# A change to a kernel

A Trainium2 kernel in Tile. Each change is traced through the code before it is run; then its result is given, and at the end why.

## The inputs

From the reference program:

~~~python
kernel_name = 'mk_adaln_ffn_d1_seqx_r2_9d275b'
~~~

The reference program's inputs, by name, type and shape:

~~~text
x: float32 [16, 512, 512]
fside_16xSxS_0: float32 [16, 512, 512]
cond_64: float32 [16, 64]
mask_BxS_bk0: bool [16, 512]
L0_cond_g_in: float32 [512]
L0_cond_null_attn_bias: float32 [16]
L0_cond_Wq: float32 [512, 1024]
L0_cond_Wkv: float32 [512, 128]
L0_cond_Wo: float32 [1024, 512]
L0_cond_g_out: float32 [512]
L0_ffn_norm_weight: float32 [512]
L0_ffn_router_weight: float32 [16, 512]
L0_ffn_router_bias: float32 [16]
L0_ffn_fc1_weight: float32 [16, 2048, 512]
L0_ffn_fc1_bias: float32 [16, 2048]
L0_ffn_fc2_weight: float32 [16, 512, 2048]
L0_ffn_fc2_bias: float32 [16, 512]
~~~

## The kernel

This version passes the check below. Parts that the changes do not touch are left out, as marked.

~~~python
from contextlib import ExitStack
import concourse.bass as bass
import concourse.tile as tile
from concourse import mybir
from concourse.masks import make_identity
from concourse._compat import with_exitstack
F32 = mybir.dt.float32
BF16 = mybir.dt.bfloat16
F16 = mybir.dt.float16
I32 = mybir.dt.int32
U8 = mybir.dt.uint8
AF = mybir.ActivationFunctionType
ALU = mybir.AluOpType
AX = mybir.AxisListType
PSUM = bass.MemoryType.PSUM
DRAM = bass.MemoryType.DRAM
P = 128
EPS = 1e-5
BIG = float(2.0**100)
@with_exitstack
def tile_adaln_ffn(
    ctx: ExitStack,
# ... lines 23 to 41 left out
):
    nc = tc.nc
    B, N, D = x.shape
    H = 2 * bias.shape[0]
    DH = null_kv.shape[1]
    E, _, F = fc1.shape
    NT = B * N
    TT = NT // P
    CAP = NT // E
    DC = D // P
    FC = F // P
    QB = N // P
    HP = H // 2
    NC = P // E
    CR = TT // NC
    G = CAP // P
# ... lines 58 to 61 left out
    SW = off[-1] + ext[-1]
    PB = 3 * (QB - 1) + QB
    toff = [sum(QB - k for k in range(kb)) for kb in range(QB)]
    TB = SW // P
    SQ = 32
    SN = P // SQ
    x_t = x.rearrange("b n d -> (b n) d")
    out_t = out.rearrange("b n d -> (b n) d")
    dram = ctx.enter_context(tc.tile_pool(name="dram", bufs=1, space=DRAM))
    table = dram.tile([NT, D], F32, name="table")
    gtab = dram.tile([NT, E], F32, name="gtab")
    ctab = dram.tile([E * TT, P], F32, name="ctab")
    causal = dram.tile([HP, P, 2, SW], F32, name="causal")
    keep = ctx.enter_context(tc.tile_pool(name="keep", bufs=1))
    ident = keep.tile([P, P], F32, name="ident")
    make_identity(nc, ident)
    lt = keep.tile([P, E, TT], F32, name="lt")
    ones = keep.tile([P, P], F32, name="ones")
    nc.vector.memset(ones, 1.0)
    same = keep.tile([P, P], F32, name="same")
# ... lines 82 to 90 left out
    ahead_of = keep.tile([P, P], F32, name="ahead_of")
# ... lines 92 to 95 left out
    same16 = keep.tile([P, P], F16, name="same16")
    nc.vector.tensor_copy(same16, same)
    ahead16 = keep.tile([P, P], F16, name="ahead16")
    nc.vector.tensor_copy(ahead16, ahead_of)
    bits = keep.tile([P, 31], I32, name="bits")
# ... lines 101 to 103 left out
        def __init__(self, engine):
            self.engine = engine
        def __getattr__(self, name):
            made = getattr(self.engine, name)
            return lambda *args, **kwargs: tc.keep_in_program_order(made(*args, **kwargs))
    te, ve, se, ge = [Pinned(a) for a in (nc.tensor, nc.vector, nc.scalar, nc.gpsimd)]
    with ExitStack() as st:
        const = st.enter_context(tc.tile_pool(name="const", bufs=1))
        work = st.enter_context(tc.tile_pool(name="work", bufs=2))
        xnp = st.enter_context(tc.tile_pool(name="xnp", bufs=QB))
        small = st.enter_context(tc.tile_pool(name="small", bufs=4))
        seq = st.enter_context(tc.tile_pool(name="seq", bufs=2))
        biasp = st.enter_context(tc.tile_pool(name="biasp", bufs=2))
        probs = st.enter_context(tc.tile_pool(name="probs", bufs=2))
        probd = st.enter_context(tc.tile_pool(name="probd", bufs=1))
        probt = st.enter_context(tc.tile_pool(name="probt", bufs=2))
        qap = st.enter_context(tc.tile_pool(name="qap", bufs=2))
        outp = st.enter_context(tc.tile_pool(name="outp", bufs=2 * HP - 2))
        ps_s = st.enter_context(tc.tile_pool(name="ps_s", bufs=4, space=PSUM))
        ps_t = st.enter_context(tc.tile_pool(name="ps_t", bufs=1, space=PSUM))
        ps_m = st.enter_context(tc.tile_pool(name="ps_m", bufs=3, space=PSUM))
        wkv_c = wkv.rearrange("(c p) n -> p c n", p=P)
        wvk_sb = const.tile([P, DC, 2 * DH], F32, name="wvk_sb")
        g_in_sb = const.tile([P, DC], F32, name="g_in_sb")
        wq_sb = const.tile([P, DC, H * DH], F32, name="wq_sb")
        nb_sb = const.tile([P, H], F32, name="nb_sb")
        nn_sb = const.tile([P, H], F32, name="nn_sb")
        vk_col = const.tile([P, 1], F32, name="vk_col")
        nv_col = const.tile([P, 1], F32, name="nv_col")
        wo_sb = const.tile([P, HP, D], F32, name="wo_sb")
        g_out_sb = const.tile([P, D], F32, name="g_out_sb")
        nw_sb = const.tile([P, D], F32, name="nw_sb")
        rw_sb = const.tile([P, DC, E], F32, name="rw_sb")
        rb_sb = const.tile([P, E], F32, name="rb_sb")
# ... lines 138 to 158 left out
        mhalf = const.tile([P, 1], F32, name="mhalf")
        nc.vector.memset(mhalf, -0.5)
        one_sb = const.tile([P, P], BF16, name="one_sb")
# ... lines 162 to 165 left out
        for i in range(2):
            km = const.tile([P, N], BF16, name=f"km{i}")
            nc.vector.memset(km, 0.0)
            kms.append(km)
        class Norm:
            def __init__(self, tag):
                self.tag = tag
            def column(self, name, n=1):
                return small.tile([P, n], F32, name=f"{self.tag}_{name}", tag=f"{self.tag}_{name}")
            def inv_sqrt(self, src, mul):
                t = self.column("t")
                ve.tensor_scalar(t, src, mul, EPS, ALU.mult, ALU.add)
                r = self.column("r")
                ge.tensor_tensor(r, t, mhalf, ALU.pow)
                return r
            def measure(self, src):
                self.src = src
                s6 = self.column("s6", nc.vector.BN_STATS_DIM)
                ve.bn_stats(s6, src)
                self.mv = self.column("mv", nc.vector.BN_AGGR_DIM)
                ve.bn_aggr(self.mv, s6)
                self.r = self.inv_sqrt(self.mv[:, 1:2], 1.0)
            def apply(self, dst):
                ve.tensor_scalar(dst, self.src, self.mv[:, 0:1], self.r, ALU.subtract, ALU.mult)
        def load_bias(p):
            bt = biasp.tile([P, 2, SW], F32, name=f"bias_{p}", tag="bias")
# ... lines 192 to 203 left out
        class Sequence:
            def __init__(self, b):
                self.b = b
                self.xts, self.xns, self.ots, self.xfs, self.zs, self.zps = {}, {}, [], {}, {}, {}
            def load(self, t):
                b = self.b
                rows = slice(b * N + t * P, b * N + (t + 1) * P)
                xt = work.tile([P, D], F32, name=f"x_{b}_{t}", tag="x")
                nc.sync.dma_start(out=xt, in_=x_t[rows, :])
                nc.sync.dma_start(out=out_t[rows, :], in_=xt)
                self.xts[t] = xt
            def turn(self, t):
                if t == 0:
                    self.xnt = seq.tile([P, DC, N], F32, name=f"xnt_{self.b}", tag="xnt")
                tp = ps_t.tile([P, DC, P], F32, name=f"xtp_{self.b}_{t}", tag="t")
                for c in range(DC):
                    te.transpose(tp[:, c, :], self.xns[t][:, c * P : (c + 1) * P], ident)
                ve.tensor_tensor(
                    self.xnt[:, :, t * P : (t + 1) * P], tp,
                    g_in_sb.unsqueeze(2).to_broadcast([P, DC, P]), ALU.mult,
                )
            def mask(self):
                m8 = small.tile([DH + 1, N], U8, name=f"m8_{self.b}", tag="m8", bufs=1)
                self.km = kms[self.b % 2]
                for r in (0, DH):
                    nc.sync.dma_start(out=m8[r : r + 1, :], in_=mask[self.b : self.b + 1, :])
                for r in (0, DH):
                    ve.tensor_scalar(
                        self.km[r : r + 1, :], m8[r : r + 1, :], BIG, -BIG, ALU.mult, ALU.add
                    )
            def keys_values(self, i):
                if i == 0:
                    self.ka = seq.tile([P, N], F32, name=f"ka_{self.b}", tag="ka")
                    self.vt = seq.tile([DH, N], F32, name=f"vt_{self.b}", tag="vt")
                toks = slice(i * N // 2, (i + 1) * N // 2)
                kp = ps_m.tile([P, N // 2], F32, name=f"kp_{self.b}_{i}", tag="m")
# ... lines 240 to 246 left out
            def turn_values(self):
                tp = ps_t.tile([P, QB, DH], F32, name=f"vtp_{self.b}", tag="t")
                for t in range(QB):
                    te.transpose(tp[:, t, :], self.vt[:, t * P : (t + 1) * P], ident[:DH, :DH])
                self.vp = seq.tile([P, QB, DH], F32, name=f"vp_{self.b}", tag="vp")
                se.copy(self.vp, tp)
            def project(self, t, i):
                b = self.b
                if i == 0:
                    self.zs[t] = work.tile([P, D], F32, name=f"z_{b}_{t}", tag="z")
                cols = slice(i * D // 2, (i + 1) * D // 2)
                op = ps_m.tile([P, D // 2], F32, name=f"op_{b}_{t}_{i}", tag="m")
# ... lines 259 to 266 left out
            def project_part(self, t, cs):
                b = self.b
                op = ps_m.tile([P, D], F32, name=f"opp_{b}_{t}_{cs[0]}", tag="m")
# ... lines 270 to 274 left out
                if cs[0] == 0:
                    self.zps[t] = xnp.tile([P, D], F32, name=f"zp_{b}_{t}", tag="xn")
# ... lines 277 to 280 left out
            def turn_router(self, t):
                b = self.b
                xf = self.xfs.pop(t)
                self.rp = ps_m.tile([P, DC, P], F32, name=f"xfp_{b}_{t}", tag="m")
                for c in range(DC):
                    te.transpose(self.rp[:, c, :], xf[:, c * P : (c + 1) * P], ident)
                self.xft = work.tile([P, DC, P], F32, name=f"xft_{b}_{t}", tag="xft")
                se.copy(self.xft, self.rp)
            def logits(self, t):
                lp = self.rp[:, 0, :E]
                for c in range(DC):
                    te.matmul(
                        lp, self.xft[:, c, :], rw_sb[:, c, :], start=(c == 0), stop=(c == DC - 1)
                    )
                ve.tensor_tensor(lt[:, :, self.b * QB + t], lp, rb_sb, ALU.add)
        class InNorm:
            def __init__(self, sq, t):
                self.sq, self.t, self.norm = sq, t, Norm("ln")
            def a(self):
                self.norm.measure(self.sq.xts.pop(self.t))
            def b(self):
                xn = xnp.tile([P, D], F32, name=f"xn_{self.sq.b}_{self.t}", tag="xn")
                self.norm.apply(xn)
                self.sq.xns[self.t] = xn
            def c(self):
                pass
            d = root = c
        class OutNorm:
            def __init__(self, sq, t):
                self.sq, self.t, self.norm = sq, t, Norm("lo")
            def a(self):
                self.z = self.sq.zs.pop(self.t)
                self.norm.measure(self.z)
            def b(self, tail=False):
                self.norm.apply(self.z)
                (ve if tail else ge).tensor_tensor(self.z, self.z, g_out_sb, ALU.mult)
            def c(self):
                sq, t = self.sq, self.t
                self.xf = work.tile([P, D], F32, name=f"xf_{sq.b}_{t}", tag="xf")
                self.ss = small.tile([P, 1], F32, name=f"ss_{sq.b}_{t}", tag="ss")
                se.activation(self.xf, self.z, AF.Square, accum_out=self.ss)
            def root(self):
                self.rr = Norm("rms").inv_sqrt(self.ss, 1.0 / D)
            def d(self):
                sq, t = self.sq, self.t
                ve.scalar_tensor_tensor(self.xf, self.z, self.rr, nw_sb, ALU.mult, ALU.mult)
                row = sq.b * N + t * P
                nc.sync.dma_start(out=table[row : row + P, :], in_=self.xf)
                sq.xfs[t] = self.xf
        class Pair:
            def __init__(self, sq, hp):
                self.sq, self.hp = sq, hp
                self.name = f"{sq.b}_{hp}"
                self.sps = {}
            def queries(self):
                qp = ps_m.tile([P, N], F32, name=f"qp_{self.name}", tag="m")
                for c in range(DC):
                    te.matmul(
                        qp, wq_sb[:, c, self.hp * P : (self.hp + 1) * P], self.sq.xnt[:, c, :],
                        start=(c == 0), stop=(c == DC - 1),
                    )
                    if c == DC // 2 - 1:
                        yield
                self.qa = qap.tile([P, N], F32, name=f"qa_{self.name}", tag="qa")
                se.activation(self.qa, qp, AF.Copy, scale=scale)
            def scores(self, *blocks):
                sq = self.sq
                sps = [
                    ps_s.tile([P, N], F32, name=f"sp_{self.name}_{j}_{blocks[0]}", tag="s")
# ... lines 350 to 367 left out
            def reduce(self, q, bias_t):
                if q == QB - 1:
                    self.pt = probs.tile([P, 2, PB, P], F32, name=f"p_{self.name}", tag="p")
                    self.nm = small.tile([P, 2, QB], F32, name=f"nm_{self.name}", tag="nm")
                    self.sm = small.tile([P, 2, QB], F32, name=f"sm_{self.name}", tag="sm")
                def blocks(a):
                    return a.rearrange("p (k c) -> p k c", c=P)
# ... lines 375 to 382 left out
            def row(self, j, q):
                return self.pt[:, j, q : q + 3 * q + 1 : 3, :]
            def exps(self, q):
                for j in range(2):
                    cols = self.row(j, q)
                    se.activation(
                        cols, cols, AF.Exp, bias=self.nm[:, j, q : q + 1], scale=-1.0,
                        accum_out=self.sm[:, j, q : q + 1],
                    )
            def sums(self):
                hp = self.hp
                ne = small.tile([P, 2, QB], F32, name=f"ne_{self.name}", tag="ne")
                ve.tensor_tensor(
                    ne, self.nm, nb_sb[:, 2 * hp : 2 * hp + 2].unsqueeze(2).to_broadcast([P, 2, QB]),
                    ALU.add,
                )
                se.activation(ne, ne, AF.Exp)
                ve.tensor_tensor(self.sm, self.sm, ne, ALU.add)
                self.rs = small.tile([P, 2, QB], F32, name=f"rs_{self.name}", tag="rs")
                ve.reciprocal(self.rs, self.sm)
            def normalize(self, *qs):
                for q in qs:
                    for j in range(2):
                        cols, r = self.row(j, q), self.rs[:, j, q : q + 1]
                        if q > 0:
                            se.activation(cols, cols, AF.Copy, scale=r)
                        else:
                            ve.tensor_scalar_mul(cols, cols, r)
            def turn(self):
                self.squares = probd.tile([P, SN, 2, TB, SQ], F32, name=f"sq_{self.name}", tag="sq")
                for at, to, n in ((0, 0, 7), (8, 7, 2), (12, 9, 1)):
                    for j in range(2):
                        ve.transpose(
                            self.squares[:, :, j, to : to + n, :].rearrange("p b n i -> p n b i"),
                            self.pt[:, j, at : at + n, :].rearrange("p n (b i) -> p n b i", i=SQ),
                        )
                self.ptt = probt.tile([P, SN, 2, TB, SQ], F32, name=f"pt_{self.name}", tag="pt")
            def move(self, engine, some):
                for i in some:
                    a, b = divmod(i, SN)
                    engine.dma_start(
                        out=self.ptt[b * SQ : (b + 1) * SQ, a],
                        in_=self.squares[a * SQ : (a + 1) * SQ, b],
                    )
            def turn_last(self):
                self.ptt = probt.tile([P, SN, 2, TB, SQ], F32, name=f"pt_{self.name}", tag="pt")
                for j in range(2):
                    for i, kbs in enumerate(((0,), (1,), (2, 3))):
                        todo = [(kb, q) for kb in kbs for q in range(kb, QB)]
                        pool, tag = ((ps_t, "t"), (ps_s, "s"))[i % 2]
                        tp = pool.tile([P, len(todo), P], F32, name=f"tp_{j}_{i}", tag=tag)
# ... lines 434 to 442 left out
            def attend(self):
                ap = ps_m.tile([P, N], F32, name=f"ap_{self.name}", tag="m")
# ... lines 445 to 453 left out
                ot = outp.tile([P, N], F32, name=f"ot_{self.name}", tag="ot")
                se.activation(ot, ap, AF.Identity, bias=nv_col)
                self.sq.ots.append(ot)
        def steps(*parts):
            for part in parts:
                if hasattr(part, "__next__"):
                    yield from part
                else:
                    part()
                yield
        def some(todo, n=None):
            while n is None or n > 0:
                if next(todo, todo) is todo:
                    return
                n = None if n is None else n - 1
        seqs = {b: Sequence(b) for b in range(B)}
        end = B - 1
        halves, norms, routes, first, ins, loads = {}, {}, {}, {}, {}, {}
# ... lines 472 to 497 left out
        for p, tiles in ins.items():
# ... lines 499 to 520 left out
        now, behind, turned, late = None, None, None, ()
# ... lines 522 to 592 left out
        ve, se, ge = nc.vector, nc.scalar, nc.gpsimd
# ... lines 594 to 604 left out
    wp1 = ctx.enter_context(tc.tile_pool(name="wp1", bufs=4))
    wp2 = ctx.enter_context(tc.tile_pool(name="wp2", bufs=4))
    w2t = ctx.enter_context(tc.tile_pool(name="w2t", bufs=1))
    rt = ctx.enter_context(tc.tile_pool(name="rt", bufs=1))
    FQ = 4
    FW = F // 2 // FQ
    def weights(e):
        w1, w2 = [], []
        for i in range(FQ):
            w = wp1.tile([P, DC, 2, FW], F32, name=f"w1_{e}_{i}", tag="w1")
            for h in range(2):
                at = h * F // 2 + i * FW
                nc.sync.dma_start(
                    out=w[:, :, h, :], in_=fc1[e, :, at : at + FW].rearrange("(c p) f -> p c f", p=P)
                )
            w1.append(w)
        for i in range(FQ):
            w = wp2.tile([P, 2, FW // P, D], F32, name=f"w2_{e}_{i}", tag="w2")
            for h in range(2):
                at = h * F // 2 + i * FW
                nc.sync.dma_start(
                    out=w[:, h], in_=fc2[e, at : at + FW, :].rearrange("(c p) d -> p c d", p=P)
                )
            w2.append(w)
        return w1, w2
    blk = rt.tile([P, E, G], F32, name="blk")
    ridx = rt.tile([P, E, G], I32, name="ridx")
    slot = rt.tile([P, G], F32, name="slot")
    nc.gpsimd.iota(slot, pattern=[[P, G]], base=0, channel_multiplier=1,
                   allow_small_or_imprecise_dtypes=True)
    e64 = rt.tile([P, E, G], F32, name="e64")
    nc.gpsimd.iota(e64, pattern=[[TT, E], [0, G]], base=0, channel_multiplier=0,
                   allow_small_or_imprecise_dtypes=True)
    b1_sb = rt.tile([P, E, FC], F32, name="b1_sb")
    nc.sync.dma_start(out=b1_sb, in_=fc1_b.rearrange("p (e c) -> p e c", e=E))
    sel = w2t.tile([P, CR, P], F32, name="sel", tag="t2")
    gate = w2t.tile([P, E, TT], F32, name="gate", tag="t3")
    first = weights(0)
    xg_p = ctx.enter_context(tc.tile_pool(name="xg_p", bufs=1))
    sp = ctx.enter_context(tc.tile_pool(name="sp", bufs=2))
    hid = ctx.enter_context(tc.tile_pool(name="hid", bufs=FC // 2))
    yp = ctx.enter_context(tc.tile_pool(name="yp", bufs=3))
    te, ve, ge = [Pinned(a) for a in (nc.tensor, nc.vector, nc.gpsimd)]
    def find(e):
        cg = sp.tile([P, G, P], F32, name=f"cg_{e}", tag="cg", bufs=1)
        for g in range(G):
            ge.indirect_dma_start(
                out=cg[:, g, :], out_offset=None, in_=ctab[:, :],
                in_offset=bass.IndirectOffsetOnAxis(ap=ridx[:, e, g : g + 1], axis=0),
            )
        return cg
    def fetch(e, cg):
        ve.tensor_tensor(cg, cg, slot.unsqueeze(2).to_broadcast([P, G, P]), ALU.is_le)
        wi = sp.tile([P, G], F32, name=f"wi_{e}", tag="wi")
        ve.tensor_reduce(wi, cg, AX.X, ALU.add)
        tok = sp.tile([P, G], I32, name=f"tok_{e}", tag="tok", bufs=3)
        ve.scalar_tensor_tensor(tok, blk[:, e, :], float(P), wi, ALU.mult, ALU.add)
        xg = xg_p.tile([P, G, D], F32, name=f"xg_{e}", tag="xg")
        for g in range(G):
            ge.indirect_dma_start(
                out=xg[:, g, :], out_offset=None, in_=table[:, :],
                in_offset=bass.IndirectOffsetOnAxis(ap=tok[:, g : g + 1], axis=0),
            )
        return tok, xg
    with ExitStack() as st:
        big = st.enter_context(tc.tile_pool(name="big", bufs=1))
        sm = st.enter_context(tc.tile_pool(name="sm", bufs=2))
        ps_c = st.enter_context(tc.tile_pool(name="ps_c", bufs=2, space=PSUM))
        ps_w = st.enter_context(tc.tile_pool(name="ps_w", bufs=2, space=PSUM))
        CN = CR * P
        l2 = big.tile([P, CR, P], F32, name="l2")
        lt_v = lt.rearrange("p e (c r) -> p (e c) r", r=CR)
        for i in range(CR // 4):
            tp = ps_w.tile([P, 4, P], F32, name=f"ltp_{i}", tag="w")
# ... lines 679 to 685 left out
        def count(flags, than, op, red):
            nc.vector.tensor_scalar(flags, l2, than, None, op, ALU.add, accum_out=red)
        gt = sel.rearrange("p r i -> p (r i)")
        cand = None
        for k in range(31, -1, -1):
            red = sm.tile([P, 1], F16, name=f"red_{k}", tag="red")
            count(gt, 0.0 if cand is None else cand.bitcast(F32), ALU.is_ge, red)
            cnt = ps_c.tile([P, 1], F32, name=f"cnt_{k}", tag="cnt")
            nc.tensor.matmul(cnt, same16, red, start=True, stop=True)
            nxt = sm.tile([P, 1], I32, name=f"cand_{k}", tag="cand", bufs=3)
# ... lines 696 to 698 left out
            else:
                if k > 0:
                    up = sm.tile([P, 1], I32, name=f"up_{k}", tag="up")
# ... lines 702 to 704 left out
                back = sm.tile([P, 1], I32, name=f"back_{k}", tag="back")
# ... lines 706 to 711 left out
        eq = big.tile([P, CN], F32, name="eq")
        red2 = sm.tile([P, 2], F16, name="red2")
        count(gt, thr, ALU.is_gt, red2[:, 0:1])
        count(eq, thr, ALU.is_equal, red2[:, 1:2])
        offp = ps_c.tile([P, 3], F32, name="offp", tag="offp", bufs=1)
        nc.tensor.matmul(offp[:, 0:2], ahead16, red2, start=True, stop=True)
        nc.tensor.matmul(offp[:, 2:3], same16, red2[:, 0:1], start=True, stop=True)
        offs = sm.tile([P, 2], F32, name="offs")
        nc.vector.tensor_copy(offs, offp[:, 0:2])
        room = sm.tile([P, 1], F32, name="room")
# ... lines 722 to 725 left out
        s_eq = big.tile([P, CN], F32, name="s_eq")
        ve.tensor_tensor_scan(s_eq, one_v, eq, 0.0, ALU.mult, ALU.add)
        upto = big.tile([P, CR, P], F32, name="upto")
# ... lines 729 to 735 left out
        def tile_ends(es):
# ... lines 737 to 742 left out
            ends = ps_w.tile([P, n, TT], F32, name=f"ends_{es.start}", tag="w")
# ... lines 744 to 748 left out
        def slot_tiles(e, ends):
            flags = hid.tile([P, G, TT], F32, name=f"flags_{e}", tag="h")
            ve.tensor_tensor(
                flags, ends.unsqueeze(1).to_broadcast([P, G, TT]),
                slot.unsqueeze(2).to_broadcast([P, G, TT]), ALU.is_le,
            )
            ve.tensor_reduce(blk[:, e, :], flags, AX.X, ALU.add)
            ve.tensor_tensor(ridx[:, e, :], blk[:, e, :], e64[:, e, :], ALU.add)
        slot_tiles(0, tile_ends(slice(0, 1))[:, 0, :])
        cg = find(0)
        groups = []
        for es in (slice(1, E // 2), slice(E // 2, E)):
            ends = tile_ends(es)
            kept = yp.tile([P, es.stop - es.start, TT], F32, name=f"kept_{es.start}", tag="y")
# ... lines 763 to 768 left out
        here = fetch(0, cg)
    xe_p = ctx.enter_context(tc.tile_pool(name="xe_p", bufs=1))
    up = ctx.enter_context(tc.tile_pool(name="up", bufs=2))
    hsp = ctx.enter_context(tc.tile_pool(name="hsp", bufs=FC // 4))
    ps_x = ctx.enter_context(tc.tile_pool(name="ps_x", bufs=1, space=PSUM))
    ps_a = ctx.enter_context(tc.tile_pool(name="ps_a", bufs=2, space=PSUM))
    ps_r = ctx.enter_context(tc.tile_pool(name="ps_r", bufs=3, space=PSUM))
    def other_slot_tiles(i):
        es, kept = groups[i]
        for g in range(G):
            flags = sp.tile([P, es.stop - es.start, TT], F32, name=f"flags_{i}_{g}", tag="cg", bufs=1)
            ve.tensor_scalar(flags, kept, slot[:, g : g + 1], None, ALU.is_le)
            ve.tensor_reduce(blk[:, es, g], flags, AX.X, ALU.add)
        ve.tensor_tensor(ridx[:, es, :], blk[:, es, :], e64[:, es, :], ALU.add)
    def over_e(a):
        return a.unsqueeze(1).to_broadcast([P, E, TT])
    def shares():
        top = sp.tile([P, TT], F32, name="top", bufs=1)
        ve.tensor_reduce(top, lt.rearrange("p e t -> p t e"), AX.X, ALU.max)
        ve.tensor_tensor(gate, lt, over_e(top), ALU.subtract)
        nc.scalar.activation(gate, gate, AF.Exp)
        yield
        gate_v = gate.rearrange("p e (c r) -> p r (e c)", r=CR)
        for i in range(CR // 4):
            tp = ps_x.tile([P, 4, P], F32, name=f"selp_{i}", tag="x")
            for r in range(4):
                te.transpose(tp[:, r, :], sel[:, 4 * i + r, :], ident)
            part = gate_v[:, 4 * i : 4 * i + 4, :]
            ve.tensor_tensor(part, part, tp, ALU.mult)
        yield
        gs = sp.tile([P, TT], F32, name="gs", bufs=1)
        ve.tensor_reduce(gs, gate.rearrange("p e t -> p t e"), AX.X, ALU.add)
        none = sp.tile([P, TT], F32, name="none", bufs=1)
        ve.tensor_scalar(none, gs, 0.0, None, ALU.is_equal)
        ve.tensor_tensor(gs, gs, none, ALU.add)
        ve.reciprocal(gs, gs)
        share = w2t.tile([P, TT, E], F32, name="share", tag="t4")
        ve.tensor_tensor(share.rearrange("p t e -> p e t"), gate, over_e(gs), ALU.mult)
        ge.dma_start(out=gtab.rearrange("(t p) e -> p t e", p=P), in_=share)
        yield
    HC, HD, HT = FC // 2, DC // 2, CAP // 2
    class Expert:
        def __init__(self, e, ws):
            self.e = e
            self.w1, self.w2 = ws
            self.sums, self.hs, self.hsums = {}, {}, {}
        def load_b2(self):
            self.b2 = sp.tile([P, D], F32, name=f"b2_{self.e}", tag="b2", bufs=1)
            nc.sync.dma_start(out=self.b2, in_=fc2_b[self.e].partition_broadcast(P))
        def turn(self, g):
            if g == 0:
                self.xe = xe_p.tile([P, DC, CAP], F32, name=f"xe_{self.e}", tag="xe")
            tp = ps_x.tile([P, DC, P], F32, name=f"xgp_{self.e}_{g}", tag="x")
            for c in range(DC):
                te.transpose(tp[:, c, :], self.xg[:, g, c * P : (c + 1) * P], ident)
            dst = self.xe[:, :, g * P : (g + 1) * P]
            if self.e == 0 and g % 2 == 1:
                nc.scalar.copy(dst, tp)
            else:
                ve.tensor_copy(dst, tp)
        def slot_sums(self):
            b = [[self.xe[:, i * HD : (i + 1) * HD, j * HT : (j + 1) * HT] for j in range(2)]
                 for i in range(2)]
            t = xe_p.tile([P, 3, HD, HT], F32, name=f"xt_{self.e}", tag="xt")
            t1, (t2, t3, t4) = b[0][1], [t[:, i] for i in range(3)]
            ve.tensor_tensor(t3, b[1][1], b[0][1], ALU.subtract)
            ve.tensor_tensor(t1, b[0][1], b[0][0], ALU.subtract)
            ve.tensor_tensor(t2, b[1][1], t1, ALU.subtract)
            ve.tensor_tensor(t4, b[1][0], t2, ALU.subtract)
            self.b, self.t = b, (t1, t2, t3, t4)
        def weight_sums(self, i):
            w = self.w1[i]
            a = [[w[:, k * HD : (k + 1) * HD, h] for k in range(2)] for h in range(2)]
            t = wp1.tile([P, 3, HD, FW], F32, name=f"ws_{self.e}_{i}", tag="ws", bufs=3)
            s1, (s2, s3, s4) = a[1][0], [t[:, i] for i in range(3)]
            ve.tensor_tensor(s3, a[0][0], a[1][0], ALU.subtract)
            ve.tensor_tensor(s1, a[1][0], a[1][1], ALU.add)
            ve.tensor_tensor(s2, s1, a[0][0], ALU.subtract)
            ve.tensor_tensor(s4, a[0][1], s2, ALU.subtract)
            self.sums[i] = a, (s1, s2, s3, s4)
        def first_layer(self, f):
            i, k = divmod(f, HC // FQ)
            a, (s1, s2, s3, s4) = self.sums[i]
            b, (t1, t2, t3, t4) = self.b, self.t
            cols = slice(k * P, (k + 1) * P)
            name = f"{self.e}_{f}"
            def product(out, w, x, start=True):
                for c in range(HD):
                    te.matmul(
                        out, w[:, c, cols], x[:, c, :],
                        start=start and c == 0, stop=(c == HD - 1), skip_group_check=not start,
                    )
            def bank(pool, tag):
                return pool.tile([P, HT], F32, name=f"{tag}_{name}_{len(self.hs)}", tag=tag)
            pa, pb, pc = bank(ps_a, "pa"), bank(ps_r, "r"), bank(ps_a, "pc")
            product(pa, a[0][0], b[0][0])
            product(pb, s2, t2)
            u2 = up.tile([P, HT], F32, name=f"u2_{name}", tag="u2")
            nc.scalar.copy(u2, pa)
            ve.tensor_tensor(u2, u2, pb, ALU.add)
            product(pc, s1, t1)
            pd = bank(ps_r, "r")
            product(pd, s3, t3)
            u3 = up.tile([P, HT], F32, name=f"u3_{name}", tag="u3")
            ve.tensor_tensor(u3, u2, pd, ALU.add)
            m, r = divmod(f, 2)
            if r == 0:
                self.hs[m] = [
                    hid.tile([P, 2, CAP], F32, name=f"h_{self.e}_{h}_{m}", tag="h") for h in range(2)
                ]
            low, high = [h[:, r] for h in self.hs[m]]
            ve.tensor_tensor(high[:, HT:], u3, pc, ALU.add)
            pe = bank(ps_r, "r")
            product(pe, a[1][1], t4)
            ve.tensor_tensor(high[:, :HT], u3, pe, ALU.add)
            product(pa, a[0][1], b[1][0], start=False)
            product(pc, s4, b[1][1], start=False)
            ve.tensor_tensor(low[:, HT:], u2, pc, ALU.add)
            lb, hb = [b1_sb[:, self.e, h * HC + f : h * HC + f + 1] for h in range(2)]
            nc.scalar.activation(low[:, :HT], pa, AF.Gelu, bias=lb)
            nc.scalar.activation(high, high, AF.Gelu, bias=hb)
            nc.scalar.activation(low[:, HT:], low[:, HT:], AF.Gelu, bias=lb)
        def hidden_sums(self, m):
            low, high = self.hs[m]
            a = [[h[:, :, j * HT : (j + 1) * HT] for h in (low, high)] for j in range(2)]
            t = hsp.tile([P, 3, 2, HT], F32, name=f"hs_{self.e}_{m}", tag="hs")
            s1, (s2, s3, s4) = a[1][0], [t[:, i] for i in range(3)]
            ve.tensor_tensor(s3, a[0][0], a[1][0], ALU.subtract)
            ve.tensor_tensor(s1, a[1][0], a[1][1], ALU.add)
            ve.tensor_tensor(s2, s1, a[0][0], ALU.subtract)
            ve.tensor_tensor(s4, a[0][1], s2, ALU.subtract)
            self.hsums[m] = a, (s1, s2, s3, s4)
        def second_sums(self, m):
            w = self.w2[m]
            b = [[w[:, h, :, j * D // 2 : (j + 1) * D // 2] for j in range(2)] for h in range(2)]
            if m == 0:
                self.t2 = [
                    w2t.tile([P, FQ, FW // P, D // 2], F32, name=f"w2t_{self.e}_{i}", tag=f"t{i}")
                    for i in (2, 3, 4)
                ]
                self.bs = {}
            t1, (t2, t3, t4) = b[0][1], [t[:, m] for t in self.t2]
            ge.tensor_tensor(t3, b[1][1], b[0][1], ALU.subtract)
            ve.tensor_tensor(t1, b[0][1], b[0][0], ALU.subtract)
            ve.tensor_tensor(t2, b[1][1], t1, ALU.subtract)
            ge.tensor_tensor(t4, b[1][0], t2, ALU.subtract)
            self.bs[m] = b, (t1, t2, t3, t4)
        def second_layer(self, i, beside):
            hs, ws = self.hsums, self.bs
            name = f"{self.e}_{i}"
            done = 0
            def product(out, pick_h, pick_w, start=True):
                nonlocal done
                for k in range(HC):
                    m, r = divmod(k, 2)
                    te.matmul(
                        out, pick_h(*hs[m])[:, r, i * P : (i + 1) * P], pick_w(*ws[m])[:, r, :],
                        start=start and k == 0, stop=(k == HC - 1), skip_group_check=not start,
                    )
                done += 1
                for part in beside.get(done, ()):
                    part()
            def bank(pool, tag):
                return pool.tile([P, D // 2], F32, name=f"{tag}_y_{name}_{done}", tag=tag)
            def finish(half, y):
                ve.tensor_tensor(y, y, self.b2, ALU.add)
                g = half * G // 2 + i
                nc.scalar.activation(y, y, AF.Copy, scale=self.gg[:, g, self.e : self.e + 1])
                ge.indirect_dma_start(
                    out=out_t,
                    out_offset=bass.IndirectOffsetOnAxis(ap=self.tok[:, g : g + 1], axis=0),
                    in_=y[:, :], in_offset=None, compute_op=ALU.add,
                )
            lo, hi = slice(0, D // 2), slice(D // 2, D)
            pa, pb, pc = bank(ps_a, "pa"), bank(ps_r, "r"), bank(ps_a, "pc")
            product(pa, lambda a, s: a[0][0], lambda b, t: b[0][0])
            product(pb, lambda a, s: s[1], lambda b, t: t[1])
            u2 = up.tile([P, D // 2], F32, name=f"u2_y_{name}", tag="u2")
            nc.scalar.copy(u2, pa)
            ve.tensor_tensor(u2, u2, pb, ALU.add)
            product(pc, lambda a, s: s[0], lambda b, t: t[0])
            pd = bank(ps_r, "r")
            product(pd, lambda a, s: s[2], lambda b, t: t[2])
            u3 = up.tile([P, D // 2], F32, name=f"u3_y_{name}", tag="u3")
            ve.tensor_tensor(u3, u2, pd, ALU.add)
            y1 = yp.tile([P, D], F32, name=f"y1_{name}", tag="y")
            ve.tensor_tensor(y1[:, hi], u3, pc, ALU.add)
            pe = bank(ps_r, "r")
            product(pe, lambda a, s: a[1][1], lambda b, t: t[3])
            ve.tensor_tensor(y1[:, lo], u3, pe, ALU.add)
            finish(1, y1)
            product(pa, lambda a, s: a[0][1], lambda b, t: b[1][0], start=False)
            y0 = yp.tile([P, D], F32, name=f"y0_{name}", tag="y")
            nc.scalar.copy(y0[:, lo], pa)
            product(pc, lambda a, s: s[3], lambda b, t: b[1][1], start=False)
            ve.tensor_tensor(y0[:, hi], u2, pc, ALU.add)
            finish(0, y0)
    now = Expert(0, first)
    now.tok, now.xg = here
    now.weight_sums(0)
    for g in range(G):
        now.turn(g)
    now.slot_sums()
    share = shares()
    cgs = {1: find(1)}
    for e in range(E):
        nxt = None
        now.load_b2()
        if e + 1 < E:
            nxt = Expert(e + 1, weights(e + 1))
        def next_tokens():
            if nxt:
                nxt.tok, nxt.xg = fetch(e + 1, cgs.pop(e + 1))
        def gates():
            now.gg = sp.tile([P, G, E], F32, name=f"gg_{e}", tag="gg")
            for g in range(G):
                ge.indirect_dma_start(
                    out=now.gg[:, g, :], out_offset=None, in_=gtab[:, :],
                    in_offset=bass.IndirectOffsetOnAxis(ap=now.tok[:, g : g + 1], axis=0),
                )
        def sums(i):
            return lambda: now.weight_sums(i)
        def some_share():
            next(share)
        def hidden(m):
            return lambda: now.hidden_sums(m)
        def second(m):
            return lambda: now.second_sums(m)
        after = (
            {0: (sums(1),), 1: (some_share, hidden(0)), 2: (sums(2),), 3: (sums(3), hidden(1)),
             4: (some_share,), 5: (some_share, gates, hidden(2), second(0)),
             6: (second(1), next_tokens, second(2)), 7: (hidden(3), second(3))} if e == 0
            else {0: (gates,), 1: (hidden(0),), 2: (sums(3),), 3: (hidden(1), second(0)),
                  4: (second(1), next_tokens), 5: (second(2), hidden(2)), 6: (second(3),),
                  7: (hidden(3),)}
        )
        for f in range(HC):
            now.first_layer(f)
            for part in after.get(f, ()):
                part()
        besides = [{}, {}]
        def find_next():
            cgs[e + 2] = find(e + 2)
        if e == 0:
            besides[0].update({1: [lambda: other_slot_tiles(0)], 3: [lambda: other_slot_tiles(1)]})
        if nxt:
            def turn(g):
                return lambda: nxt.turn(g)
            def sums_ahead(i):
                return lambda: nxt.weight_sums(i)
            for i, n, part in (
                (0, 3, find_next if e + 2 < E else None), (0, 2, turn(0)), (0, 4, turn(1)), (0, 6, turn(2)), (0, 7, turn(3)),
                (1, 1, nxt.slot_sums), (1, 2, sums_ahead(0)), (1, 4, sums_ahead(1)),
                (1, 6, sums_ahead(2)),
            ):
                if part:
                    besides[i].setdefault(n, []).append(part)
        for i in range(2):
            now.second_layer(i, besides[i])
        now = nxt
def kernel(**inputs):
# ... lines 1030 to 1032 left out
    def a(name):
        return np.asarray(inputs[name])
    E, F, D = a("L0_ffn_fc1_weight").shape
    bias = a("fside_16xSxS_0")
    bias = bias.reshape(bias.shape[0] // 2, 2, -1, P, bias.shape[2])
    bias = np.concatenate(
        [bias[:, :, q, :, : P * (q + 1)] for q in range(bias.shape[2])], axis=-1
    ).transpose(0, 2, 1, 3)
# ... lines 1041 to 1060 left out
    arrays, args = {}, []
    for name, value in given:
        value = np.ascontiguousarray(value)
        arrays[f"in_{name}_dram"] = value
        args.append(
            nc.dram_tensor(
# ... lines 1067 to 1069 left out
    args.append(
        nc.dram_tensor("out_0_dram", a("x").shape, mybir.dt.float32, kind="ExternalOutput").ap()
# ... lines 1072 to 1077 left out
~~~

## The check

Each version is built for the chip and then run in the instruction-level simulator with its race detector on. The run must end, and the outputs must be finite and agree with the reference within bounds. A version can fail by a data race, a semaphore race, a deadlock, NaN or inf, wrong values, a read of memory that it has not written, or a refusal by the build. The simulator fills memory that was never written with NaN and refuses most reads of bytes that still belong to an earlier tile. Tile gives a tile its slot at its first write; tiles of one tag take their slots in the order in which the code first writes them, while other ready work may be reordered; a deadlock over slots is found when the kernel is built. The race detector takes semaphore waits and drains, with what follows from them, as order. Queue order serves between TensorE's matmuls and transposes, except in the row-tile case below; on another engine it does not order a compute instruction's write after an earlier compute instruction's read, whatever the distance. It also counts as data races, when nothing orders them, two engines on one PSUM bank and 32-partition quadrant, reads included; two matmuls from different row tiles of one tiling mode into one bank and quadrant; and two Pool instructions in which different Q7 cores both read or both write the same 16 partitions, the cores being counted from each operand's start partition. A wait on an engine's compute instruction covers its earlier compute instructions. Most reads of SBUF or PSUM bytes last written under another tensor's name are refused, padding included.

## Change 1, to the kernel above

~~~diff
--- before.py
+++ after.py
@@ -653,19 +653,35 @@
                 in_offset=bass.IndirectOffsetOnAxis(ap=ridx[:, e, g : g + 1], axis=0),
             )
         return cg
-    def fetch(e, cg):
+    def locate(e, cg):
         ve.tensor_tensor(cg, cg, slot.unsqueeze(2).to_broadcast([P, G, P]), ALU.is_le)
         wi = sp.tile([P, G], F32, name=f"wi_{e}", tag="wi")
         ve.tensor_reduce(wi, cg, AX.X, ALU.add)
         tok = sp.tile([P, G], I32, name=f"tok_{e}", tag="tok", bufs=3)
         ve.scalar_tensor_tensor(tok, blk[:, e, :], float(P), wi, ALU.mult, ALU.add)
+        return tok
+    def fetch(e, tok):
         xg = xg_p.tile([P, G, D], F32, name=f"xg_{e}", tag="xg")
         for g in range(G):
             ge.indirect_dma_start(
                 out=xg[:, g, :], out_offset=None, in_=table[:, :],
                 in_offset=bass.IndirectOffsetOnAxis(ap=tok[:, g : g + 1], axis=0),
             )
-        return tok, xg
+        return xg
+    HC, HD, HT = FC // 2, DC // 2, CAP // 2
+    def weight_sums(e, i, w):
+        a = [[w[:, k * HD : (k + 1) * HD, h] for k in range(2)] for h in range(2)]
+        t = wp1.tile([P, 3, HD, FW], F32, name=f"ws_{e}_{i}", tag="ws", bufs=3)
+        s1, (s2, s3, s4) = a[1][0], [t[:, n] for n in range(3)]
+        return (a, (s1, s2, s3, s4)), [
+            lambda: ve.tensor_tensor(s3, a[0][0], a[1][0], ALU.subtract),
+            lambda: ve.tensor_tensor(s1, a[1][0], a[1][1], ALU.add),
+            lambda: ve.tensor_tensor(s2, s1, a[0][0], ALU.subtract),
+            lambda: ve.tensor_tensor(s4, a[0][1], s2, ALU.subtract),
+        ]
+    def each(todo):
+        for part in todo:
+            part()
     with ExitStack() as st:
         big = st.enter_context(tc.tile_pool(name="big", bufs=1))
         sm = st.enter_context(tc.tile_pool(name="sm", bufs=2))
@@ -766,9 +782,16 @@
         ve.tensor_tensor(eq, eq, s_eq, ALU.mult)
         ve.tensor_tensor(gt, gt, eq, ALU.add)
         slot_tiles(1, groups[0][1][:, 0, :])
-        here = fetch(0, cg)
+        first_sums = {}
+        first_sums[0], todo = weight_sums(0, 0, first[0][0])
+        each(todo)
+        here = locate(0, cg)
+        here = here, fetch(0, here)
+        for i in (1, 2):
+            first_sums[i], todo = weight_sums(0, i, first[0][i])
+            each(todo)
     xe_p = ctx.enter_context(tc.tile_pool(name="xe_p", bufs=1))
-    up = ctx.enter_context(tc.tile_pool(name="up", bufs=2))
+    up = ctx.enter_context(tc.tile_pool(name="up", bufs=1))
     hsp = ctx.enter_context(tc.tile_pool(name="hsp", bufs=FC // 4))
     ps_x = ctx.enter_context(tc.tile_pool(name="ps_x", bufs=1, space=PSUM))
     ps_a = ctx.enter_context(tc.tile_pool(name="ps_a", bufs=2, space=PSUM))
@@ -806,7 +829,6 @@
         ve.tensor_tensor(share.rearrange("p t e -> p e t"), gate, over_e(gs), ALU.mult)
         ge.dma_start(out=gtab.rearrange("(t p) e -> p t e", p=P), in_=share)
         yield
-    HC, HD, HT = FC // 2, DC // 2, CAP // 2
     class Expert:
         def __init__(self, e, ws):
             self.e = e
@@ -837,67 +859,68 @@
             ve.tensor_tensor(t4, b[1][0], t2, ALU.subtract)
             self.b, self.t = b, (t1, t2, t3, t4)
         def weight_sums(self, i):
-            w = self.w1[i]
-            a = [[w[:, k * HD : (k + 1) * HD, h] for k in range(2)] for h in range(2)]
-            t = wp1.tile([P, 3, HD, FW], F32, name=f"ws_{self.e}_{i}", tag="ws", bufs=3)
-            s1, (s2, s3, s4) = a[1][0], [t[:, i] for i in range(3)]
-            ve.tensor_tensor(s3, a[0][0], a[1][0], ALU.subtract)
-            ve.tensor_tensor(s1, a[1][0], a[1][1], ALU.add)
-            ve.tensor_tensor(s2, s1, a[0][0], ALU.subtract)
-            ve.tensor_tensor(s4, a[0][1], s2, ALU.subtract)
-            self.sums[i] = a, (s1, s2, s3, s4)
-        def first_layer(self, f):
-            i, k = divmod(f, HC // FQ)
-            a, (s1, s2, s3, s4) = self.sums[i]
+            self.sums[i], todo = weight_sums(self.e, i, self.w1[i])
+            return todo
+        def first_layer(self, m, beside):
+            a, (s1, s2, s3, s4) = self.sums[m]
             b, (t1, t2, t3, t4) = self.b, self.t
-            cols = slice(k * P, (k + 1) * P)
-            name = f"{self.e}_{f}"
+            name = f"{self.e}_{m}"
             def product(out, w, x, start=True):
-                for c in range(HD):
-                    te.matmul(
-                        out, w[:, c, cols], x[:, c, :],
-                        start=start and c == 0, stop=(c == HD - 1), skip_group_check=not start,
-                    )
-            def bank(pool, tag):
-                return pool.tile([P, HT], F32, name=f"{tag}_{name}_{len(self.hs)}", tag=tag)
-            pa, pb, pc = bank(ps_a, "pa"), bank(ps_r, "r"), bank(ps_a, "pc")
+                for r in range(2):
+                    for c in range(HD):
+                        te.matmul(
+                            out[:, r, :], w[:, c, r * P : (r + 1) * P], x[:, c, :],
+                            start=start and c == 0, stop=(c == HD - 1), skip_group_check=not start,
+                        )
+            def bank(pool, tag, of):
+                return pool.tile([P, 2, HT], F32, name=f"{of}_{name}", tag=tag)
+            def gelu(a, h, r):
+                f = h * HC + 2 * m + r
+                nc.scalar.activation(a[0], a[1], AF.Gelu, bias=b1_sb[:, self.e, f : f + 1])
+            each(beside[0])
+            pa, pb, pc = bank(ps_a, "pa", "pa"), bank(ps_r, "r", "pb"), bank(ps_a, "pc", "pc")
             product(pa, a[0][0], b[0][0])
             product(pb, s2, t2)
-            u2 = up.tile([P, HT], F32, name=f"u2_{name}", tag="u2")
+            u2 = up.tile([P, 2, HT], F32, name=f"u2_{name}", tag="u2")
             nc.scalar.copy(u2, pa)
             ve.tensor_tensor(u2, u2, pb, ALU.add)
+            each(beside[1])
             product(pc, s1, t1)
-            pd = bank(ps_r, "r")
+            pd = bank(ps_r, "r", "pd")
             product(pd, s3, t3)
-            u3 = up.tile([P, HT], F32, name=f"u3_{name}", tag="u3")
+            u3 = up.tile([P, 2, HT], F32, name=f"u3_{name}", tag="u3")
             ve.tensor_tensor(u3, u2, pd, ALU.add)
-            m, r = divmod(f, 2)
-            if r == 0:
-                self.hs[m] = [
-                    hid.tile([P, 2, CAP], F32, name=f"h_{self.e}_{h}_{m}", tag="h") for h in range(2)
-                ]
-            low, high = [h[:, r] for h in self.hs[m]]
-            ve.tensor_tensor(high[:, HT:], u3, pc, ALU.add)
-            pe = bank(ps_r, "r")
+            low, high = self.hs[m] = [
+                hid.tile([P, 2, CAP], F32, name=f"h_{self.e}_{h}_{m}", tag="h") for h in range(2)
+            ]
+            left, right = slice(0, HT), slice(HT, CAP)
+            ve.tensor_tensor(high[:, :, right], u3, pc, ALU.add)
+            each(beside[2])
+            pe = bank(ps_r, "r", "pe")
             product(pe, a[1][1], t4)
-            ve.tensor_tensor(high[:, :HT], u3, pe, ALU.add)
+            ve.tensor_tensor(high[:, :, left], u3, pe, ALU.add)
+            each(beside[3])
             product(pa, a[0][1], b[1][0], start=False)
             product(pc, s4, b[1][1], start=False)
-            ve.tensor_tensor(low[:, HT:], u2, pc, ALU.add)
-            lb, hb = [b1_sb[:, self.e, h * HC + f : h * HC + f + 1] for h in range(2)]
-            nc.scalar.activation(low[:, :HT], pa, AF.Gelu, bias=lb)
-            nc.scalar.activation(high, high, AF.Gelu, bias=hb)
-            nc.scalar.activation(low[:, HT:], low[:, HT:], AF.Gelu, bias=lb)
+            ve.tensor_tensor(low[:, :, right], u2, pc, ALU.add)
+            for r in range(2):
+                gelu((high[:, r, :], high[:, r, :]), 1, r)
+            for r in range(2):
+                gelu((low[:, r, left], pa[:, r, :]), 0, r)
+            for r in range(2):
+                gelu((low[:, r, right], low[:, r, right]), 0, r)
         def hidden_sums(self, m):
             low, high = self.hs[m]
             a = [[h[:, :, j * HT : (j + 1) * HT] for h in (low, high)] for j in range(2)]
             t = hsp.tile([P, 3, 2, HT], F32, name=f"hs_{self.e}_{m}", tag="hs")
             s1, (s2, s3, s4) = a[1][0], [t[:, i] for i in range(3)]
-            ve.tensor_tensor(s3, a[0][0], a[1][0], ALU.subtract)
-            ve.tensor_tensor(s1, a[1][0], a[1][1], ALU.add)
-            ve.tensor_tensor(s2, s1, a[0][0], ALU.subtract)
-            ve.tensor_tensor(s4, a[0][1], s2, ALU.subtract)
             self.hsums[m] = a, (s1, s2, s3, s4)
+            return [
+                lambda: ve.tensor_tensor(s3, a[0][0], a[1][0], ALU.subtract),
+                lambda: ve.tensor_tensor(s1, a[1][0], a[1][1], ALU.add),
+                lambda: ve.tensor_tensor(s2, s1, a[0][0], ALU.subtract),
+                lambda: ve.tensor_tensor(s4, a[0][1], s2, ALU.subtract),
+            ]
         def second_sums(self, m):
             w = self.w2[m]
             b = [[w[:, h, :, j * D // 2 : (j + 1) * D // 2] for j in range(2)] for h in range(2)]
@@ -908,11 +931,13 @@
                 ]
                 self.bs = {}
             t1, (t2, t3, t4) = b[0][1], [t[:, m] for t in self.t2]
-            ge.tensor_tensor(t3, b[1][1], b[0][1], ALU.subtract)
-            ve.tensor_tensor(t1, b[0][1], b[0][0], ALU.subtract)
-            ve.tensor_tensor(t2, b[1][1], t1, ALU.subtract)
-            ge.tensor_tensor(t4, b[1][0], t2, ALU.subtract)
             self.bs[m] = b, (t1, t2, t3, t4)
+            return [
+                lambda: ve.tensor_tensor(t3, b[1][1], b[0][1], ALU.subtract),
+                lambda: ve.tensor_tensor(t1, b[0][1], b[0][0], ALU.subtract),
+                lambda: ve.tensor_tensor(t2, b[1][1], t1, ALU.subtract),
+                lambda: ve.tensor_tensor(t4, b[1][0], t2, ALU.subtract),
+            ]
         def second_layer(self, i, beside):
             hs, ws = self.hsums, self.bs
             name = f"{self.e}_{i}"
@@ -965,20 +990,26 @@
             finish(0, y0)
     now = Expert(0, first)
     now.tok, now.xg = here
-    now.weight_sums(0)
+    now.sums = first_sums
     for g in range(G):
         now.turn(g)
     now.slot_sums()
     share = shares()
-    cgs = {1: find(1)}
+    cgs, toks = {1: find(1)}, {}
+    def some_share():
+        next(share)
     for e in range(E):
         nxt = None
         now.load_b2()
         if e + 1 < E:
             nxt = Expert(e + 1, weights(e + 1))
+        def place(n):
+            if n < E:
+                toks[n] = locate(n, cgs.pop(n))
         def next_tokens():
             if nxt:
-                nxt.tok, nxt.xg = fetch(e + 1, cgs.pop(e + 1))
+                nxt.tok = toks.pop(e + 1)
+                nxt.xg = fetch(e + 1, nxt.tok)
         def gates():
             now.gg = sp.tile([P, G, E], F32, name=f"gg_{e}", tag="gg")
             for g in range(G):
@@ -986,43 +1017,44 @@
                     out=now.gg[:, g, :], out_offset=None, in_=gtab[:, :],
                     in_offset=bass.IndirectOffsetOnAxis(ap=now.tok[:, g : g + 1], axis=0),
                 )
-        def sums(i):
-            return lambda: now.weight_sums(i)
-        def some_share():
-            next(share)
-        def hidden(m):
-            return lambda: now.hidden_sums(m)
-        def second(m):
-            return lambda: now.second_sums(m)
-        after = (
-            {0: (sums(1),), 1: (some_share, hidden(0)), 2: (sums(2),), 3: (sums(3), hidden(1)),
-             4: (some_share,), 5: (some_share, gates, hidden(2), second(0)),
-             6: (second(1), next_tokens, second(2)), 7: (hidden(3), second(3))} if e == 0
-            else {0: (gates,), 1: (hidden(0),), 2: (sums(3),), 3: (hidden(1), second(0)),
-                  4: (second(1), next_tokens), 5: (second(2), hidden(2)), 6: (second(3),),
-                  7: (hidden(3),)}
-        )
-        for f in range(HC):
-            now.first_layer(f)
-            for part in after.get(f, ()):
-                part()
+        if e == 0:
+            now.first_layer(0, ([some_share], now.weight_sums(3), [], []))
+            now.first_layer(1, ([some_share], now.hidden_sums(0), [some_share], []))
+            gates()
+            t = [now.second_sums(m) for m in range(FQ)]
+            hs = now.hidden_sums(1)
+            now.first_layer(2, (t[0][:3], [lambda: place(1)] + t[1][:1], t[1][1:3] + hs[:1], hs[1:3]))
+            next_tokens()
+            h2 = now.hidden_sums(2)
+            now.first_layer(3, (hs[3:] + t[2][:2], t[2][2:3] + t[3][:3], h2[:2], h2[2:]))
+            late = [part[3] for part in t]
+        else:
+            gates()
+            next_tokens()
+            ws, t = now.weight_sums(3), now.second_sums(0)
+            now.first_layer(0, (ws[:2], ws[2:], t[:2], t[2:]))
+            for m in range(1, FQ):
+                t, hs = now.second_sums(m), now.hidden_sums(m - 1)
+                now.first_layer(m, (t[:2], t[2:] + hs[:2], hs[2:3], hs[3:]))
+            late = []
+        each(now.hidden_sums(FQ - 1) + late)
         besides = [{}, {}]
-        def find_next():
-            cgs[e + 2] = find(e + 2)
+        def beside(i, n, part, *args):
+            besides[i].setdefault(n, []).append(lambda: part(*args))
+        def find_late():
+            if e + 2 < E:
+                cgs[e + 2] = find(e + 2)
         if e == 0:
-            besides[0].update({1: [lambda: other_slot_tiles(0)], 3: [lambda: other_slot_tiles(1)]})
+            beside(0, 1, other_slot_tiles, 0)
+            beside(0, 6, other_slot_tiles, 1)
         if nxt:
-            def turn(g):
-                return lambda: nxt.turn(g)
-            def sums_ahead(i):
-                return lambda: nxt.weight_sums(i)
-            for i, n, part in (
-                (0, 3, find_next if e + 2 < E else None), (0, 2, turn(0)), (0, 4, turn(1)), (0, 6, turn(2)), (0, 7, turn(3)),
-                (1, 1, nxt.slot_sums), (1, 2, sums_ahead(0)), (1, 4, sums_ahead(1)),
-                (1, 6, sums_ahead(2)),
-            ):
-                if part:
-                    besides[i].setdefault(n, []).append(part)
+            for g, n in enumerate((2, 4, 6, 7)):
+                beside(0, n, nxt.turn, g)
+            beside(0, 3, find_late)
+            beside(1, 1, nxt.slot_sums)
+            for i, n in enumerate((2, 4, 6)):
+                beside(1, n, lambda i: each(nxt.weight_sums(i)), i)
+            beside(1, 5, place, e + 2)
         for i in range(2):
             now.second_layer(i, besides[i])
         now = nxt
~~~

### Trace

1. The diff, hunk by hunk:
- `fetch` splits into `locate` (tags `cg`, `wi`, `tok`) and `fetch` (tag `xg`). `weight_sums` becomes a function returning four vector lambdas (tag `ws`, `bufs=3`). `each` is added and `HC, HD, HT` move up.
- In the routing block, weight sums 0, 1 and 2 of expert 0 are now made there.
- `up` goes from 2 buffers to 1, with tiles twice as large.
- `first_layer(m, beside)` handles two column blocks r per call, in `[P, 2, HT]` PSUM tiles (tags `pa`, `pc`, `r`), with side work at four points.
- `hidden_sums` and `second_sums` return lists; two Pool ops move to the vector engine.
- In the main loop, `place`/`toks` are added, the side work is reordered, and `other_slot_tiles(1)` moves from (0,3) to (0,6).

2. Sizes. The old `after` keys run 0 to 7, so HC = 8, FC = 16, F = 2048 and FW = 256. `turn` runs g = 0..3, so G = 4, CAP = 512 and HT = 256. `tp` of `[P, DC, P]` F32 in one bank allows DC up to 4, and four is consistent with HD = 2. CAP = NT/E gives CR = E²/32. `range(CR // 4)` must cover all of CR, so E = 16 and TT = 64 fit (the name `e64` agrees). Groups are then experts 1..7 and 8..15.

3. Space. In `up`, the old sum is 2 tags x 2 buffers x 1 KiB = 4 KiB; the new one is 2 x 1 x 2 KiB = 4 KiB. A PSUM tile `[P, 2, HT]` is 2 x 256 x 4 = 2048 bytes, one bank exactly. Banks: pa 2, pc 2, r 3, x 1, total 8. This closes by the count.

4. Engine legality. The `second_sums` ops moved from Pool to vector read and write SBUF. `ve.tensor_tensor(u2, u2, pb, ...)` has one PSUM input, as the Trainium skill's PSUM page requires. `gelu` takes a `[P, HT]` slice with a `[P, 1]` bias. All are legal operands.

5. Writers of new reads. `locate(1)` reads `cg_1`, written by `find(1)` before the loop. `find(2)` at (0,3) reads `ridx[:, 2]`, written by `other_slot_tiles(0)` at (0,1), whose group covers 1..7. `gates` for e = 0 follows the third `some_share`, which writes `gtab`. These reads have writers.

6. PSUM written-bits. `product(pa, a[0][0], b[0][0])` runs r = 0 (c = 0 with start, c = 1), then r = 1 (c = 0 with start, c = 1). Both blocks are in one 2 KiB bank. By the Trainium skill's PSUM page, a first matmul clears the bits of the whole bank on its quadrants. So r = 1's start clears r = 0's bits and leaves its data. Is r = 0 touched again without start? Yes: `product(pa, a[0][1], b[1][0], start=False)`. Its first matmul at r = 0 finds the bits clear and overwrites the earlier product. `product(pc, s4, b[1][1], start=False)` does the same to pc. Thus `low[:, 0, left]` and `low[:, 0, right]` lose a term: finite wrong values, on every schedule, if the kernel gets to run.

7. Tag `ws`, three slots. Routing writes `ws_0_0`, `ws_0_1` and `ws_0_2`. The fourth tile, `ws_0_3`, is first written by the `s3` lambda of `now.weight_sums(3)`, in `each(beside[1])` of `first_layer(0, ...)`. It must take the slot of `ws_0_0`. When is `ws_0_0` released? Its last read is `product(pc, s4, b[1][1], start=False)` of that same call, written later.

8. Can the tensor engine get there while the vector engine waits? Vector ops are pinned by `Pinned(nc.vector)`, so after the waiting `s3` write come the `u3` add and then `ve.tensor_tensor(high[:, :, right], u3, pc, ALU.add)`. The tensor engine can do pc, pd (second `r` slot) and pe (third `r` slot), and the second pa product once the scalar copy has read pa. The second pc product writes pc, which the `high[:, :, right]` op must first have read. That op is behind the waiting write. The cycle is: `ws_0_3` write, `high` add, second pc product, release of `ws_0_0`, `ws_0_3` write. Nothing breaks it.

9. A check against the old code: there `sums(3)` for e = 0 came after f = 3, and for e > 0 after f = 2, when f = 0 and 1 (all users of weight sums 0) were already issued. The old order had a free slot and the new one does not. For e > 0 the new `ws[:2]` sits in `beside[0]`, even earlier; its three slots hold sums 0..2 of the same expert, so it closes the same kind of cycle.

10. Tag `cg`, one slot. In e = 0's second layer: (0,1) `other_slot_tiles(0)`, (0,3) `find_late` writing `cg_2`, (0,6) `other_slot_tiles(1)` writing `flags_1_0`, (1,5) `place(2)`. `flags_1_0` needs `cg_2` released; the readers of `cg_2` are the vector ops of `locate(2)`, pinned after `flags_1_0`. That is a second cycle. Formerly `other_slot_tiles(1)` came first in the list at 3, before `find_next`.

11. Tag `tok`, three slots: `tok_0`, `tok_1` and `tok_2` come before `tok_0`'s scatter in the last `finish(0, y0)`, and `tok_3` comes during expert 1, after those scatters. This fits.

12. Tag `xg`, one slot: `fetch(1)` comes after all of expert 0's `turn` reads. Tag `h`: eight tiles per expert against `bufs=FC // 2` = 8, the same as before.

13. Ranking. Steps 7 to 10 give two slot cycles, certain because tag order and pinned vector order are both fixed; these are found while the kernel is built. Step 6 is certain too but shows only in a run. The left-out lines do not bear on either. The forecast is a deadlock over slots, first on `ws_0_3`.

Verdict before the run: it deadlocks (chance of passing: 2 in 100).

### Result

The version deadlocked.

~~~text
DeadlockException: Deadlock detected!
Tile b2_1_19130 (needed by I-19131, InstDMACopy from kernel.py::839) is waiting for a slot of tag 'b2' of pool 'sp' (bufs=1); all of that tag's slots are held by b2_0_18555.
Tile w2_1_0_18569 (needed by I-18570, InstDMACopy from kernel.py::625) is waiting for a slot of tag 'w2' of pool 'wp2' (bufs=4); all of that tag's slots are held by w2_0_0_18037, w2_0_1_18040, w2_0_2_18043, w2_0_3_18046.
Tile ws_0_3_18581 (needed by I-18600, InstTensorTensor from kernel.py::108) is waiting for a slot of tag 'ws' of pool 'wp1' (bufs=3); all of that tag's slots are held by ws_0_0_18457, ws_0_1_18480, ws_0_2_18485.
Tile w1_1_1_18560 (needed by I-18561, InstDMACopy from kernel.py::617) is waiting for a slot of tag 'w1' of pool 'wp1' (bufs=4); all of that tag's slots are held by w1_0_1_18028, w1_0_2_18031, w1_0_3_18034, w1_1_0_18557.
If the tiles on a line above must be live at the same time, raise bufs= for their tag or give some of them another tag.
  line 1105, in kernel: with tile.TileContext(nc) as tc:
~~~

## Trying a fix

Steps 7 to 9 found this: `ws_0_3`, needed by I-18600, waits on `ws_0_0` of tag `ws`, bufs=3. The sums must follow `first_layer(0)` for every expert. Steps 6 and 10 remain behind it: `pa`/`pc` bits cleared between r blocks, and `flags_1_0` after `cg_2`. All three are mended.

~~~diff
--- before.py
+++ after.py
@@ -871,5 +871,6 @@
                         te.matmul(
                             out[:, r, :], w[:, c, r * P : (r + 1) * P], x[:, c, :],
-                            start=start and c == 0, stop=(c == HD - 1), skip_group_check=not start,
+                            start=start and r == 0 and c == 0, stop=(c == HD - 1),
+                            skip_group_check=not start or r > 0,
                         )
             def bank(pool, tag, of):
@@ -1019,6 +1020,6 @@
                 )
         if e == 0:
-            now.first_layer(0, ([some_share], now.weight_sums(3), [], []))
-            now.first_layer(1, ([some_share], now.hidden_sums(0), [some_share], []))
+            now.first_layer(0, ([some_share], [], [], []))
+            now.first_layer(1, ([some_share], now.weight_sums(3) + now.hidden_sums(0), [some_share], []))
             gates()
             t = [now.second_sums(m) for m in range(FQ)]
@@ -1032,9 +1033,10 @@
             gates()
             next_tokens()
-            ws, t = now.weight_sums(3), now.second_sums(0)
-            now.first_layer(0, (ws[:2], ws[2:], t[:2], t[2:]))
+            t = now.second_sums(0)
+            now.first_layer(0, ([], [], t[:2], t[2:]))
             for m in range(1, FQ):
                 t, hs = now.second_sums(m), now.hidden_sums(m - 1)
-                now.first_layer(m, (t[:2], t[2:] + hs[:2], hs[2:3], hs[3:]))
+                ws = now.weight_sums(3) if m == 1 else []
+                now.first_layer(m, (ws[:2] + t[:2], ws[2:] + t[2:] + hs[:2], hs[2:3], hs[3:]))
             late = []
         each(now.hidden_sums(FQ - 1) + late)
@@ -1047,5 +1049,5 @@
         if e == 0:
             beside(0, 1, other_slot_tiles, 0)
-            beside(0, 6, other_slot_tiles, 1)
+            beside(0, 3, other_slot_tiles, 1)
         if nxt:
             for g, n in enumerate((2, 4, 6, 7)):
~~~

The fourth weight sums now start after every product on `ws_0_0` has been issued, and still precede block 3. `other_slot_tiles(1)` is listed at 3 before `find_late`, so `cg_2` comes last. One start per bank leaves the r = 1 bits clear, so that block overwrites first and both blocks accumulate later. Slot counts and space are unchanged. The main risk is how the group check and the written-memory check take an r = 1 matmul without start; a pass is likely. Chance of passing: 82 in 100.

The patched version passed the check.

The run confirms that the patched version builds and passes; it was not run on a chip. The patch cures the slot cycle for the check. "The sums must follow `first_layer(0)`" is too strong: at `each(beside[3])` the write would come after the `high[:, :, right]` add, which breaks the cycle too. It gives up placing the fourth sums inside `first_layer(0)`. No run tested the matmul and `other_slot_tiles` hunks alone, so neither is proven.

## Why change 1 failed

The rule, from the code and the message: if no other slot of its tag can come free, a first write that needs a slot must not precede, in a pinned order, its holder's last reader or anything that this reader waits for. Before the change the fourth weight sums were written between calls of `first_layer`, after both column blocks that read the first sums. No instruction that those products wait for stood behind the write.

On a chip. The build stops while the instructions are being ordered, so no program exists and nothing reaches a chip.

The trace in hindsight. The forecast of the trace was right. Steps 7 and 8 decided it: the fourth `ws` tile against three slots, then the pinned `high` add ahead of the second `pc` product. The message settles the holders and the waiting tile.

One detail is false: step 4 says that `gelu` takes a `[P, HT]` slice, but its `high` calls take `high[:, r, :]`, which is `[P, CAP]`; the forecast does not rest on it. Recounted: `up` 4 KiB before and after, a PSUM tile 2048 bytes, eight banks, seven products per second-layer call, so the `tok` order holds.

Step 2 takes 16 experts as a value that fits, partly from the name `e64`; the cycle does not rest on it. Step 10's `cg` cycle, step 9's case for later experts and step 6's lost terms are sound by the code, but the build stopped before any of them showed. The patched version mends them together, so its pass shows none of them alone.

To carry over. When side work is moved into the middle of a layer on a pinned engine, check for each first write whether its tag still has a free slot. If not, check whether the holder's last reader is itself placed after that write on the same engine, or waits, directly or through others, on an instruction that is.
